# A change to a kernel

A Trainium2 kernel in raw Bass. Each change is traced through the code before it is run; then its result is given, and at the end why.

## The inputs

The reference program's inputs, by name, type and shape:

~~~text
x: float32 [8, 256, 128]
ctx_1024: float32 [8, 512, 128]
mask_BxS2_ff1: float32 [8, 512]
mask_BxS2_bf1: bool [8, 512]
L0_xattn_Wq: float32 [128, 128]
L0_xattn_bq: float32 [128]
L0_xattn_Wk: float32 [128, 128]
L0_xattn_bk: float32 [128]
L0_xattn_Wv: float32 [128, 128]
L0_xattn_bv: float32 [128]
L0_xattn_Wo: float32 [128, 128]
L0_xattn_bo: float32 [128]
L0_xattn_g0: float32 [128]
L0_xattn_b0: float32 [128]
L0_xattn_g1: float32 [128]
L0_xattn_b1: float32 [128]
L0_ffn_wqkv: float32 [2, 128, 1536]
L0_ffn_q_scale: float32 [2, 64]
L0_ffn_k_scale: float32 [2, 64]
L0_ffn_wo: float32 [2, 512, 128]
L0_ffn_ln_g: float32 [2, 128]
L0_ffn_ln_b: float32 [2, 128]
L0_ffn_w1: float32 [2, 128, 682]
L0_ffn_b1: float32 [2, 682]
L0_ffn_w2: float32 [2, 341, 128]
L0_ffn_b2: float32 [2, 128]
L1_xattn_Wq: float32 [128, 128]
L1_xattn_bq: float32 [128]
L1_xattn_Wk: float32 [128, 128]
L1_xattn_bk: float32 [128]
L1_xattn_Wv: float32 [128, 128]
L1_xattn_bv: float32 [128]
L1_xattn_Wo: float32 [128, 128]
L1_xattn_bo: float32 [128]
L1_ffn_sg: float32 [352, 128]
L1_ffn_su: float32 [352, 128]
L1_ffn_sd: float32 [128, 352]
L1_ffn_rg: float32 [7, 352, 128]
L1_ffn_ru: float32 [7, 352, 128]
L1_ffn_rd: float32 [7, 128, 352]
L1_ffn_wr: float32 [7, 128]
L1_ffn_rb: float32 [7]
L2_xattn_router_w: float32 [1, 128]
L2_xattn_q_w: float32 [128, 128]
L2_xattn_kv_w: float32 [256, 128]
L2_xattn_out_w: float32 [128, 128]
L2_ffn_Wr: float32 [128, 8]
L2_ffn_Wg: float32 [8, 128, 256]
L2_ffn_Wu: float32 [8, 128, 256]
L2_ffn_Wd: float32 [8, 256, 128]
L2_ffn_Sg: float32 [128, 256]
L2_ffn_Su: float32 [128, 256]
L2_ffn_Sd: float32 [256, 128]
L3_xattn_Wq: float32 [128, 1024]
L3_xattn_bq: float32 [1024]
L3_xattn_Wk: float32 [128, 1024]
L3_xattn_bk: float32 [1024]
L3_xattn_Wv: float32 [128, 1024]
L3_xattn_bv: float32 [1024]
L3_xattn_Wo: float32 [1024, 128]
L3_xattn_bo: float32 [128]
L3_ffn_ln1_w: float32 [128]
L3_ffn_ln1_b: float32 [128]
L3_ffn_ln2_w: float32 [128]
L3_ffn_ln2_b: float32 [128]
L3_ffn_conv_w: float32 [128, 1, 3]
L3_ffn_attn_w: float32 [128, 384]
L3_ffn_proj_w: float32 [128, 128]
L3_ffn_router_w: float32 [128, 4]
L3_ffn_expert_wv: float32 [4, 128, 1024]
L3_ffn_expert_proj: float32 [4, 512, 128]
~~~

## The kernel

This version passes the check below. Parts that the changes do not touch are left out, as marked.

~~~python
from contextlib import ExitStack
import concourse.bass as bass
from concourse import mybir
ds = bass.ds
F32 = mybir.dt.float32
BF16 = mybir.dt.bfloat16
I32 = mybir.dt.int32
U8 = mybir.dt.uint8
ALU = mybir.AluOpType
ACT = mybir.ActivationFunctionType
AX_X = mybir.AxisListType.X
AX_XY = mybir.AxisListType.XY
P = 128
B = 8
S = 256
SK = 512
C = 128
TOK = B * S
TILES = TOK // P
QT = S // P
KT = SK // P
GROUP = 512
GROUPS = TOK // GROUP
GT = GROUP // P
L0_HEADS, L0F_HEADS, L1_HEADS, L2_HEADS, L3_HEADS, L3F_HEADS = 8, 8, 16, 16, 16, 16
WIDE = 64
L0F_HID = 341
L1F_EXPERTS, L1F_HID = 7, 352
L2F_EXPERTS, L2F_HID = 8, 256
L3F_EXPERTS, L3F_HID = 4, 512
# ... lines 31 to 36 stand in the diff
CHUNKS_L0F = L0F_HEADS * WIDE // P
def pieces(n):
    return [(a, min(P, n - a)) for a in range(0, n, P)]
XW = {
    "L0x": [("wq", C), ("wq_plain", C), ("wk", C), ("wv", C), ("wo", C), ("bq", 1), ("bk", 1), ("bq_row", C), ("bv_row", C),
            ("bo_row", C), ("g0_row", C), ("b0_row", C), ("g1_row", C), ("b1_row", C), ("g0", 1), ("b0", 1)],
    "L1x": [("wq", C), ("wk", C), ("wv", C), ("wo", C), ("bq", 1), ("bk", 1), ("bv_row", C), ("bo_row", C)],
    "L2x": [("wq", C), ("wk", C), ("wv", C), ("wo", C), ("router_wide", P), ("l2_ropeq", QT * C),
            ("l2_ropek", SK), ("own_head", L2_HEADS // 2), ("lane", 1), ("earlier", QT * S)],
    "L3x": [("wq", CHUNKS_L3 * C), ("wk", CHUNKS_L3 * C), ("wv", CHUNKS_L3 * C), ("wo", CHUNKS_L3 * C),
            ("bq", CHUNKS_L3), ("bk", CHUNKS_L3), ("bv", CHUNKS_L3), ("bo_row", C)],
}
FW = {
    "L0f": [(n + str(d), c) for d in (0, 1) for n, c in (
        ("wqkv", 3 * CHUNKS_L0F * C), ("wo", CHUNKS_L0F * C), ("w1", 2 * L0F_HID), ("w2", 3 * C), ("qs_row", WIDE),
        ("ks_row", WIDE), ("g", 1), ("b", 1), ("b1", 6), ("b2_row", C))]
           + [("band", QT * S), ("xq_cos", QT * WIDE), ("xq_sin", QT * WIDE),
              ("xk_cos", QT * WIDE), ("xk_sin", QT * WIDE)],
    "L1f": [("experts", L1F_EXPERTS * (2 * L1F_HID + 3 * C)), ("gate", L1F_HID), ("up", L1F_HID), ("down", 3 * C),
            ("router", L1F_EXPERTS), ("rb_row", L1F_EXPERTS)],
    "L2f": [("experts", L2F_EXPERTS * (2 * L2F_HID + 2 * C)), ("gate", L2F_HID), ("up", L2F_HID), ("down", 2 * C),
            ("router", L2F_EXPERTS)],
    "L3f": [("experts", L3F_EXPERTS * (2 * L3F_HID + 4 * C)), ("wq", C), ("wqr", C), ("wk", C),
            ("wkr", C), ("wv", C), ("wo", C), ("conv", 3), ("g1", 1), ("b1", 1), ("g2", 1), ("b2", 1), ("g2_row", C),
            ("b2_row", C), ("router", L3F_EXPERTS), ("causal", QT * S), ("l3f_cos", 2 * S), ("l3f_sin", 2 * S)],
}
CW = [("ident", P), ("before", 64), ("above", P), ("full", TILES), ("order", 48), ("home", 2 * TILES)]
def most_tiles(experts, keep):
    return (keep * TOK + experts * (P - 1)) // P
def width(table):
    return sum(n for _, n in table)
def views(tile, table):
    out, at = {}, 0
    for name, n in table:
        out[name] = tile[:, at:at + n]
        at += n
    return out
def row(ap, *counts):
    for _ in counts:
        ap = ap.unsqueeze(1)
    return ap.broadcast_to([P, *counts, ap.shape[-1]])
def each(ap, n):
    return ap.unsqueeze(len(ap.shape)).broadcast_to([*ap.shape, n])
class Steps:
    def __init__(self, eng, sem, base=0):
        self.eng, self.sem, self.base, self.n = eng, sem, base, 0
    def done(self, ins):
        ins.then_inc(self.sem, 1)
        self.n += 1
        self.eng.wait_ge(self.sem, self.base + self.n)
class Memory:
    def __init__(self, nc, ctx):
        def sb(name, shape, dt=F32):
            return ctx.enter_context(nc.sbuf_tensor(name, shape, dt))
        self.x = sb("x", [P, TILES, C])
        self.xn = sb("xn", [P, TILES, C])
        self.h = sb("h", [P, TILES, C])
        self.o = sb("o", [P, TILES, C])
        self.hT = sb("hT", [P, TOK])
        self.ctxT = sb("ctxT", [P, B * SK])
# ... lines 97 to 127 left out
    def hold_wide(self, nc, ctx, tag):
        def sb(name, shape, dt=F32):
            return ctx.enter_context(nc.sbuf_tensor(f"{tag}_{name}", shape, dt))
# ... lines 131 to 141 left out
        self.total = sb("total", [P, 16, 2])
        self.inverse = sb("inverse", [P, 16, 2])
        self.o_now = sb("o_now", [P, C])
        q = self.qT[:, :, :].rearrange("p c n -> p (c n)")
        self.qk = q[:, 0:SK + S]
        self.qk_rest = q[:, SK + S:2 * (SK + S)]
        self.qk_part = sb("qk_part", [P, 3, SK + S], BF16)
        self.v_narrow = sb("v_narrow", [P, 2, KT, C])
        self.kS = self.kT[:, :, :].rearrange("p c n -> p (c n)").bitcast(BF16).rearrange(
            "p (two c n) -> p two c n", two=2, n=SK)
        self.qS = self.v[:, :, :].rearrange("p c n -> p (c n)").bitcast(BF16).rearrange(
            "p (two h n) -> p two h n", two=2, n=S)
        self.allowed = self.ctx_now[:, 0:QT * S // 2].bitcast(BF16).rearrange("p (t k) -> p t k", t=QT)
        self.pS = ps("pS", [P, 2, 1024])
        self.pT = ps("pT", [P, 2, 512])
        self.pO = ps("pO", [P, 2, 2, P])
        self.pG = ps("pG", [P, 512])
        self.banks = self.pS[:, :, :].rearrange("p a (b n) -> p (a b) n", b=2)
    def hold_routed(self, nc, ctx, tag, experts, keep):
        def sb(name, shape, dt=F32):
            return ctx.enter_context(nc.sbuf_tensor(f"{tag}_{name}", shape, dt))
        def ps(name, shape):
            return ctx.enter_context(nc.psum_tensor(f"{tag}_{name}", shape, F32))
        self.staged = sb("staged", [P, keep, TILES, ROW])
        self.arrived = sb("arrived", [P, RING, ROW])
        self.tokT = sb("tokens_turned", [P, 2, P])
        self.fired = sb("fired", [P, 2, 512])
        self.hid = sb("hidden", [P, 2, 512])
        self.hidT = sb("hidden_turned", [P, 2, 512])
        self.leaving = sb("leaving", [P, RING, C])
        self.back = sb("back", [P, keep, TILES, C])
        self.gated = sb("gated", [P, 2, 512])
        self.shared = sb("shared", [P, 2, 512])
        self.chosen = sb("chosen", [P, keep, TILES, experts])
        self.part = sb("part", [P, keep, TILES, experts])
        self.share = sb("share", [P, keep, TILES])
        self.slot = sb("slot", [P, keep, TILES], I32)
        self.member = sb("member", [P, TILES + 1, experts], BF16)
        self.filled = sb("filled", [P, experts, TILES])
        self.tiles_of = sb("tiles_of", [P, experts])
        self.first_parts = sb("first_parts", [P, experts, experts])
        self.first = sb("first", [P, experts])
        self.last = sb("last", [1, experts])
        self.passed = sb("passed", [1, most_tiles(experts, keep), experts])
        self.owner = sb("owner", [1, most_tiles(experts, keep)])
        self.table = sb("table", [1, most_tiles(experts, keep)], I32)
        self.pS = ps("pS", [P, 2, 1024])
        self.pT = ps("pT", [P, 2, 512])
        self.pO = ps("pO", [P, 512])
        self.pG = ps("pG", [P, 512])
        self.banks = self.pS[:, :, :].rearrange("p a (b n) -> p (a b) n", b=2)
    def hold_local(self, nc, ctx, tag):
        def sb(name, shape, dt=F32):
            return ctx.enter_context(nc.sbuf_tensor(f"{tag}_{name}", shape, dt))
        def ps(name, shape):
            return ctx.enter_context(nc.psum_tensor(f"{tag}_{name}", shape, F32))
        self.qT = sb("qT", [P, 2, CHUNKS_L0F, S])
        self.kT = sb("kT", [P, 2, CHUNKS_L0F, S])
        self.v = sb("v", [P, 3, QT, L0F_HEADS * WIDE])
        self.prob = sb("prob", [P, 3, 2, 3 * P])
        self.probT = sb("probT", [P, 2, 2, 3 * P])
        self.oT = sb("o_turned", [P, 2, CHUNKS_L0F, S])
# ... lines 204 to 209 stand in the diff
        self.inverse = sb("inverse", [P, 3, 2, QT])
        self.pS = ps("pS", [P, 2, 512])
        self.pT = ps("pT", [P, 2, 512])
        self.pO = ps("pO", [P, 512])
        self.pG = ps("pG", [P, 3, 512])
    def hold_chosen(self, nc, ctx, tag):
        def sb(name, shape, dt=F32):
            return ctx.enter_context(nc.sbuf_tensor(f"{tag}_{name}", shape, dt))
        def ps(name, shape):
            return ctx.enter_context(nc.psum_tensor(f"{tag}_{name}", shape, F32))
        pairs = L2_HEADS // 2
        self.kT = sb("kT", [P, 2, SK])
        self.q_block = sb("q_block", [P, 2, pairs // 2, 2 * L2_CAP])
        self.v = sb("v", [P, 2, KT, C])
        self.prob = sb("prob", [P, 2, 2, SK])
        self.probT = sb("probT", [P, 2, 2, SK])
        self.top = sb("row_top", [P, 2, 2])
        self.total = sb("row_total", [P, 2, pairs])
        self.inverse = sb("inverse", [P, pairs])
        self.o_pair = sb("o_pair", [P, 2, C])
        self.pS = ps("pS", [P, 4, SK])
        self.pT = ps("pT", [P, 2, 512])
        self.pO = ps("pO", [P, 512])
        self.pG = ps("pG", [P, 512])
    def hold_pairs(self, nc, ctx, tag):
        def sb(name, shape, dt=F32):
            return ctx.enter_context(nc.sbuf_tensor(f"{tag}_{name}", shape, dt))
        def ps(name, shape):
            return ctx.enter_context(nc.psum_tensor(f"{tag}_{name}", shape, F32))
        self.kT = sb("kT", [P, 3, SK])
        self.qT = sb("qT", [P, 3, S])
        self.v = sb("v", [P, 5, KT, P])
        self.prob = sb("prob", [P, 2, 2, QT, SK])
        self.probT = sb("probT", [P, 2, 2, KT, S])
        self.oT = sb("o_turned", [P, 2, CHUNKS_L3, S])
        self.mask_now = sb("mask_now", [P, 2, SK])
        self.top = sb("row_top", [P, 2, 2, QT])
        self.total = sb("row_total", [P, 2, 2, QT])
        self.inverse = sb("inverse", [P, 2, 2, QT])
        self.pS = ps("pS", [P, 4, SK])
        self.pT = ps("pT", [P, 2, 512])
        self.pO = ps("pO", [P, 512])
        self.pG = ps("pG", [P, 512])
    def hold_causal(self, nc, ctx, tag):
        def sb(name, shape, dt=F32):
            return ctx.enter_context(nc.sbuf_tensor(f"{tag}_{name}", shape, dt))
        def ps(name, shape):
            return ctx.enter_context(nc.psum_tensor(f"{tag}_{name}", shape, F32))
        quads = L3F_HEADS // 4
        self.kqS = sb("stacks", [P, 3, L3F_HEADS // 2, 2, S], BF16)
        self.prob = sb("prob_by_key", [P, 3, 3, 4 * P])
        self.v = sb("value_ones", [P, 2, QT, L3F_HEADS, C // L3F_HEADS + 1])
        self.top = sb("row_top", [P, 3, 8])
        self.top_part = sb("top_part", [P, 3, 16], BF16)
        self.top_earlier = sb("top_earlier", [P, 4])
        self.top_row = sb("top_row", [8, 3, S], BF16)
        self.inverse = sb("inverse", [P, QT, L3F_HEADS])
        self.qk = sb("qk_flat", [P, 2 * S])
        self.qk_rest = sb("qk_rest", [P, 2 * S])
        self.qk_part = sb("qk_part", [P, 2, 6, S], BF16)
# ... lines 270 to 277 left out
        def sb(name, shape, dt=F32):
            return ctx.enter_context(nc.sbuf_tensor(f"{tag}_{name}", shape, dt))
# ... lines 280 to 303 left out
    def sem(self, name):
        s = self.nc.alloc_semaphore(f"{self.name}_{name}")
        self.sems.append(s)
        return s
# ... lines 308 to 317 left out
class Normalization:
    def __init__(self, ph, tag=""):
        self.measured = ph.sem(tag + "measured")
        self.varied = ph.sem(tag + "varied")
        self.rooted = ph.sem(tag + "rooted")
        self.inverted = ph.sem(tag + "inverted")
# ... lines 324 to 326 left out
    def act(self, act, m, n, src, dst):
        act.wait_ge(self.varied, n)
        act.activation(m.std[:, :], m.var[:, :], ACT.Sqrt).then_inc(self.rooted, 1)
# ... lines 330 to 347 left out
    def rescale(self, dve, m, n, src, dst, eps):
        dve.tensor_scalar(m.var[:, :], m.moments[:, :, 1], eps, None, ALU.add).then_inc(self.varied, 1)
        dve.wait_ge(self.rooted, n)
        dve.reciprocal(m.rstd[:, :], m.std[:, :]).then_inc(self.inverted, 1)
        dve.wait_ge(self.inverted, n)
# ... lines 353 to 407 left out
def prepare(nc, m, name, mask=None):
    with Phase(nc, name + "_prepare") as ph:
        norm = Normalization(ph)
# ... lines 411 to 421 left out
        def _(dve):
            norm.dve(dve, m, 1, m.x, m.xn, 1e-5)
            if mask is not None:
                dve.wait_ge(loaded, 16)
                split_mask(Steps(dve, steps), dve, m)
# ... lines 427 to 430 left out
        def _(act):
            norm.act(act, m, 1, m.x, m.xn)
# ... lines 433 to 436 left out
        def _(pe):
            for g in (0, 2, 1, 3):
                pe.wait_ge(norm.low if g < 2 else norm.high, g % 2 + 1)
# ... lines 440 to 584 left out
def cross_phase(nc, m, name, w, heads, lag, lead, values_at, warm=0, with_q=False, mask=False, fetch=None):
    dh = C // heads
    scale = 1.0 / float(C if with_q else dh) ** 0.5
    with Phase(nc, name) as ph:
# ... lines 589 to 733 left out
        def _(dve):
            dve.memset(m.kS[:, 0, :, :], 1.0).then_inc(a.constant, 1)
            for j in a.slots:
# ... lines 737 to 771 left out
                if back is not None:
                    b, t = back
                    dve.wait_ge(a.o_turned, QT * b + t + 1)
                    dve.reciprocal(m.inverse[:, t, :], sums()[:, :, dh]).then_inc(a.o_inverted, 1)
# ... lines 776 to 807 left out
def l0_xattn_finish(nc, m, w):
    with Phase(nc, "L0x_finish") as ph:
        turned, copied, projected, biased = (ph.sem(n) for n in ("turned", "copied", "projected", "biased"))
        low_scaled, high_scaled, summed, scaled, kept = (ph.sem(n) for n in (
            "low_scaled", "high_scaled", "summed", "scaled", "kept"))
# ... lines 813 to 817 left out
        def _(dve):
# ... lines 819 to 824 left out
            for i, g in enumerate(order):
# ... lines 826 to 834 left out
                dve.scalar_tensor_tensor(out=wide(out), in0=wide(out), scalar=0.0, in1=wide(here),
                                         op0=ALU.max, op1=ALU.add).then_inc(summed, 1)
                dve.wait_ge(summed, i + 1)
# ... lines 838 to 892 left out
def xattn_finish(nc, m, name, w, x, bias=True):
    with Phase(nc, name + "_finish") as ph:
        steps, turned, copied, projected = (ph.sem(n) for n in ("steps", "turned", "copied", "projected"))
        @ph.block.vector
        def _(dve):
            st = Steps(dve, steps)
# ... lines 899 to 920 left out
def key_mask_phase(nc, m, name, mask):
    n = B * SK // P
    with Phase(nc, name + "_mask") as ph:
# ... lines 924 to 945 left out
        def _(dve):
            st = Steps(dve, steps)
# ... lines 948 to 950 left out
            st.done(dve.reciprocal(m.mask_rest[:, 0, :], m.mask_in[:, :]))
# ... lines 952 to 955 left out
def moe_phase(nc, m, name, x, experts, sizes, func, biases, row_bias=None, residual=None):
# ... lines 957 to 959 left out
    with Phase(nc, name) as ph:
# ... lines 961 to 1004 left out
        def _(dve):
            st = Steps(dve, biased)
# ... lines 1007 to 1032 left out
class Dispatch:
# ... lines 1034 to 1066 left out
    def rank_dve(self, dve, m, st):
# ... lines 1068 to 1073 left out
        if self.softmax:
# ... lines 1075 to 1078 left out
            st.done(dve.reciprocal(m.rstd[:, :], m.var[:, :]))
            st.done(dve.tensor_tensor(p, p, each(m.rstd[:, :], E), ALU.mult))
        other = p.unsqueeze(2).broadcast_to([P, TILES, E, E])
        before = m.k["before"].rearrange("p (e f) -> p e f", f=8)[:, 0:E, 0:E].unsqueeze(1).broadcast_to([P, TILES, E, E])
# ... lines 1083 to 1088 left out
        for k in range(self.keep):
            last = dve.tensor_scalar(m.chosen[:, k], rank, float(k), None, ALU.is_equal)
        st.done(last)
    def share_dve(self, dve, m, st):
# ... lines 1093 to 1098 left out
        st.done(dve.reciprocal(m.rstd[:, :], m.sum[:, :]))
        st.done(dve.tensor_tensor(m.staged[:, :, :, SHARE], m.share[:, :, :],
                                  m.rstd[:, :].unsqueeze(1).broadcast_to([P, self.keep, TILES]), ALU.mult))
    def place_dve(self, dve, m, st):
# ... lines 1103 to 1106 left out
        before = m.k["before"].rearrange("p (e f) -> p e f", f=8)[:, 0:E, 0:E]
# ... lines 1108 to 1110 left out
        st.done(dve.scalar_tensor_tensor(out=place, in0=row(m.first[:, :], TILES), scalar=float(P),
# ... lines 1112 to 1118 left out
    def list_dve(self, dve, m, st, tiles):
# ... lines 1120 to 1124 left out
        dve.tensor_scalar(m.table[:, :], m.owner[:, :], E - 1.0, float(self.stride), ALU.min,
# ... lines 1126 to 1133 left out
def routed_phase(nc, m, name, mail, w, src, hidden, bias=None, softmax=True, eps=None, shared=False, residual=None, fetch=None):
# ... lines 1135 to 1149 left out
    with Phase(nc, name) as ph:
# ... lines 1151 to 1178 left out
        def _(pool):
            pool.tensor_copy(m.staged[:, :, :, ID].bitcast(I32),
# ... lines 1181 to 1189 left out
            for j in range(J):
                pool.wait_ge(answered, j + 1)
                pool.indirect_dma_start(
                    out=mail.answer[:, :],
                    out_offset=bass.IndirectOffsetOnAxis(ap=m.arrived[:, j % RING, ID:SHARE].bitcast(I32), axis=0),
# ... lines 1195 to 1290 left out
        def _(dve):
# ... lines 1292 to 1320 left out
            st = Steps(dve, route.steps)
# ... lines 1322 to 1356 left out
def affine_phase(nc, m, name, src, dst, scale, shift, back=False, columns=None):
    with Phase(nc, name) as ph:
        steps, turned, copied = ph.sem("steps"), ph.sem("turned"), ph.sem("copied")
        norm = Normalization(ph)
# ... lines 1361 to 1363 left out
        def _(dve):
            st = Steps(dve, steps)
# ... lines 1366 to 1368 left out
            norm.dve(dve, m, 1, src, dst, 1e-5)
            if scale is not None:
                norm.scale_dve(dve, m, 1, st, dst[:, :, :], scale, shift)
# ... lines 1372 to 1379 left out
        def _(act):
            if back:
                turn_out_act(act, m, flat, turned, copied)
            norm.act(act, m, 1, src, dst)
            for g in (0, 2):
                act.wait_ge(turned, first + g + 1)
                if columns is None:
                    act.activation(m.hT[:, g * 512:(g + 1) * 512], m.banks[:, g, :], ACT.Copy)
                else:
                    act.activation(m.hT[:, g * 512:(g + 1) * 512], m.banks[:, g, :], ACT.Identity,
                                   scale=columns[0], bias=columns[1])
        @ph.block.tensor
        def _(pe):
            if back:
                turn_pe(pe, m, m.hT[:, :].rearrange("p (t c) -> p t c", c=P), turned)
            if scale is None:
                norm.wait(pe, 1)
            else:
                pe.wait_ge(steps, 2)
            turn_pe(pe, m, dst, turned)
def shift_phase(nc, m, name, y, w=None, turn_cos=None, turn_sin=None):
    half = C // 2
    with Phase(nc, name) as ph:
        turned, cleared = ph.sem("turned"), ph.sem("cleared")
        shifted = m.hT[half:C, :].rearrange("p (b s) -> p b s", s=S)
        @ph.block.gpsimd
        def _(pool):
            pool.memset(shifted[:, :, 0:1], 0.0).then_inc(cleared, 1)
            pool.wait_ge(cleared, 1)
            if w is not None:
                for n, (scale, cos, sin) in enumerate(((w["qs_row"], "xq_cos", "xq_sin"),
                                                       (w["ks_row"], "xk_cos", "xk_sin"))):
                    c = w[cos].rearrange("p (t d) -> p t d", d=WIDE)
                    s = w[sin].rearrange("p (t d) -> p t d", d=WIDE)
                    at = slice(2 * n, 2 * n + 2)
                    h = WIDE // 2
                    pool.tensor_tensor(turn_cos[:, at, :], c, row(scale, QT), ALU.mult)
                    pool.tensor_tensor(turn_sin[:, at, 0:h], s[:, :, 0:h], row(scale[:, h:WIDE], QT), ALU.mult)
                    pool.tensor_tensor(turn_sin[:, at, h:WIDE], s[:, :, h:WIDE], row(scale[:, 0:h], QT), ALU.mult)
        @ph.block.tensor
        def _(pe):
            turn_pe(pe, m, y, turned)
        def move(g, copy):
            bank = m.banks[:, g, :].rearrange("p (b s) -> p b s", s=S)
            copy(m.hT[0:half, g * 512:(g + 1) * 512], m.banks[0:half, g, :])
            copy(shifted[:, 2 * g:2 * g + 2, 1:S], bank[half:C, :, 0:S - 1])
        @ph.block.scalar
        def _(act):
            for g in (0, 2):
                act.wait_ge(turned, g + 1)
                move(g, lambda dst, src: act.activation(dst, src, ACT.Copy))
        @ph.block.vector
        def _(dve):
            for g in (1, 3):
                dve.wait_ge(turned, g + 1)
                move(g, lambda dst, src: dve.tensor_copy(dst, src))
class Bands:
    START = 2
    def __init__(self, ph):
        self.count = B * CHUNKS_L0F
        self.slots = range(-13, self.count + 8)
# ... lines 1441 to 1447 stand in the diff
        self.taken_q, self.taken_k = ph.sem("taken_q"), ph.sem("taken_k")
        self.made_v, self.taken_v = ph.sem("made_v"), ph.sem("taken_v")
        self.scored, self.topped, self.exped = ph.sem("scored"), ph.sem("topped"), ph.sem("exped")
        self.reversed, self.normed = ph.sem("reversed"), ph.sem("normed")
        self.turned, self.first_copied, self.second_copied = (ph.sem(n) for n in ("turned", "first_copied", "second_copied"))
        self.weighed, self.weighed_out = ph.sem("weighed"), ph.sem("weighed_out")
        self.projected, self.added = ph.sem("projected"), ph.sem("added")
    def is_pair(self, u):
        return 0 <= u < self.count
    def where(self, u):
        return divmod(u, CHUNKS_L0F)
    def tile_at(self, slot, firsts):
        for t, first in enumerate(firsts):
            b, late = divmod(slot - first, CHUNKS_L0F)
            if late == 0 and 0 <= b < B:
                return b, t
        return None
def local_phase(nc, m, name, w, y, turn_cos, turn_sin, fetch=None):
    CH, W = CHUNKS_L0F, CHUNKS_L0F * P
    h = WIDE // 2
    MAKE, ROTATE, MEASURE, JOIN = (-13, -12), (-12, -11), (-10, -9), (-10, -9)
    INVERT, DIVIDE, TURN, VALUE, OUT = (-8,), (-7, -6), (-3, -2), (-3, -2), (8, 11)
    with Phase(nc, name) as ph:
        a = Bands(ph)
        fetch_sync(ph, fetch)
        nth = lambda b, t: QT * b + t + 1
        bankq, bankk, bankv = (m.pG[:, n, :] for n in range(3))
        rotating = [wide(r).rearrange("p (t a n) -> p t a n", t=QT, n=W) for r in (m.h, m.o, m.sel)]
        swapped = m.key_mask[:, :].bitcast(F32).rearrange("p (t a n) -> p t a n", t=QT, n=W)
        first, second = slice(0, P), slice(P + WIDE, 3 * P)
        prob = lambda u: m.prob[:, u % 3, :, :]
        probT = lambda u, i: m.probT[:, u % 2, i, :]
        band = (w["band"][:, 0:P], w["band"][:, S + WIDE:2 * S])
        def by_head(ap):
            return ap.rearrange("p a (h d) -> p a h d", d=WIDE)
        @ph.block.gpsimd
        def _(pool):
            pool.memset(m.prob[:, :, :, P:P + WIDE].rearrange("p u i n -> p (u i) n"), 0.0).then_inc(a.blanked, 1)
            for j in a.slots:
                at = a.tile_at(j, ROTATE)
                if at is not None and at[0] >= a.START:
                    b, t = at
                    pool.wait_ge(a.taken_raw, nth(b, t))
                    pool.wait_ge(a.summed, nth(b - 1, t))
                    raw = m.raw[:, t].rearrange("p a n -> p (a n)")
                    pool.tensor_tensor(m.squares[:, t, :], raw, raw, ALU.mult).then_inc(a.squared, 1)
                at = a.tile_at(j, JOIN)
                if at is not None:
                    b, t = at
                    pool.wait_ge(a.rotated, nth(b, t))
                    here = rotating[b % 3][:, t]
                    pool.tensor_tensor(here, here, swapped[:, t], ALU.add).then_inc(a.joined, 1)
                u = j - 1
                if a.is_pair(u):
                    pool.wait_ge(a.reversed, u + 1)
                    pool.tensor_tensor(prob(u)[:, :, first], prob(u)[:, :, first],
                                       each(m.inverse[:, u % 3, :, 0], P), ALU.mult)
                    pool.tensor_tensor(prob(u)[:, :, second], prob(u)[:, :, second],
                                       each(m.inverse[:, u % 3, :, 1], P + WIDE), ALU.mult).then_inc(a.normed, 1)
                at = a.tile_at(j, DIVIDE)
                if at is not None:
                    b, t = at
                    pool.wait_ge(a.inverted, b + 1)
                    pool.wait_ge(a.joined, nth(b, t))
                    heads = rotating[b % 3][:, t].rearrange("p a (h d) -> p (a h) d", d=WIDE)
                    pool.tensor_tensor(heads, heads, each(m.inv_norm[:, t, :], WIDE), ALU.mult).then_inc(a.divided, 1)
        @ph.block.tensor
        def _(pe):
# ... lines 1516 to 1536 left out
            for j in a.slots:
                if a.is_pair(j):
                    b, c = a.where(j)
                    if c == 0:
                        pe.wait_ge(a.taken_q, nth(b, 1))
                        pe.wait_ge(a.taken_k, nth(b, 1))
# ... lines 1543 to 1545 left out
                at = a.tile_at(j, MAKE)
                if at is not None:
# ... lines 1548 to 1554 left out
                    free_qk = ((a.taken_raw, nth(b, t)),)
                at = a.tile_at(j, TURN)
                if at is not None:
# ... lines 1558 to 1560 left out
                    pe.wait_ge(a.divided, nth(b, t))
# ... lines 1562 to 1566 left out
                    free_qk = ((a.taken_q, nth(b, t)), (a.taken_k, nth(b, t)))
# ... lines 1568 to 1578 left out
                at = a.tile_at(j, VALUE)
                if at is not None:
# ... lines 1581 to 1585 left out
                    free_v = (a.taken_v, nth(b, t))
                at = a.tile_at(j, OUT)
                if at is not None:
                    b, t = at
                    pe.wait_ge(*free_v)
                    pe.wait_ge(a.weighed_out, CH * (b + 1))
                    for c in range(CH):
                        last = pe.matmul(bankv[:, 0:C], m.oT[:, b % 2, c, t * P:(t + 1) * P],
                                         w["wo"][:, c * C:(c + 1) * C], start=c == 0, stop=c == CH - 1)
                    last.then_inc(a.projected, 1)
                    free_v = (a.added, nth(b, t))
                u = j - 3
                if a.is_pair(u):
                    b, c = a.where(u)
                    pe.wait_ge(a.first_copied, u + 1)
                    pe.wait_ge(a.second_copied, u + 1)
                    pe.wait_ge(a.taken_v, nth(b, 1))
                    if u > 0:
                        pe.wait_ge(a.weighed_out, u)
                    weigh(u)
        @ph.block.scalar
        def _(act):
            for j in a.slots:
                u = j - 3
                if a.is_pair(u):
                    act.wait_ge(a.turned, u + 1)
                    if u >= 2:
                        act.wait_ge(a.weighed, u - 1)
                    act.activation(probT(u, 0), m.pT[:, 0, 0:3 * P], ACT.Copy).then_inc(a.first_copied, 1)
                u = j - 4
                if a.is_pair(u):
                    b, c = a.where(u)
                    act.wait_ge(a.weighed, u + 1)
                    if b >= 2:
                        act.wait_ge(a.projected, QT * (b - 1))
                    act.activation(m.oT[:, b % 2, c, :], m.pO[:, 0:S], ACT.Copy).then_inc(a.weighed_out, 1)
                if a.is_pair(j):
                    for t, part in enumerate((first, second)):
                        for i in range(2):
                            act.wait_ge(a.topped, 4 * j + 2 * t + i + 1)
                            act.activation(prob(j)[:, i, part], prob(j)[:, i, part], ACT.Exp, scale=-1.0,
                                           bias=m.top[:, j % 3, i, t:t + 1],
                                           accum_out=m.total[:, j % 3, i, t:t + 1]).then_inc(a.exped, 1)
                at = a.tile_at(j, MAKE)
                if at is not None:
                    b, t = at
                    act.wait_ge(a.made_qk, nth(b, t))
                    if b > a.START:
                        act.wait_ge(a.squared, nth(b - 1 - a.START, t))
                    if b > 0:
                        act.wait_ge(a.rotated, nth(b - 1, t))
                    if 0 < b < a.START:
                        act.wait_ge(a.summed, nth(b - 1, t))
                    for n, bank in enumerate((bankq, bankk)):
                        last = act.activation(m.raw[:, t, n, :], bank, ACT.Copy)
                        if b < a.START:
                            last = act.activation(m.squares[:, t, n * W:(n + 1) * W], bank, ACT.Square)
                    last.then_inc(a.taken_raw, 1)
                at = a.tile_at(j, TURN)
                if at is not None:
                    b, t = at
                    act.wait_ge(a.turned_qk, nth(b, t))
                    if b >= 2:
# ... lines 1649 to 1661 stand in the diff
                    act.wait_ge(a.made_v, nth(b, t))
                    if b >= 3:
                        act.wait_ge(a.weighed, CH * (b - 2))
                    act.activation(m.v[:, b % 3, t, :], bankv, ACT.Copy).then_inc(a.taken_v, 1)
        @ph.block.vector
        def _(dve):
            for j in a.slots:
                u = j - 1
                if a.is_pair(u):
                    dve.wait_ge(a.exped, 4 * (u + 1))
                    dve.reciprocal(m.inverse[:, u % 3, :, :], m.total[:, u % 3, :, :]).then_inc(a.reversed, 1)
                u = j - 3
                if a.is_pair(u):
                    dve.wait_ge(a.turned, u + 1)
                    if u >= 2:
                        dve.wait_ge(a.weighed, u - 1)
                    dve.tensor_copy(probT(u, 1), m.pT[:, 1, 0:3 * P]).then_inc(a.second_copied, 1)
                if a.is_pair(j):
                    dve.wait_ge(a.scored, j + 1)
                    if j == 0:
                        dve.wait_ge(a.blanked, 1)
                    if j >= 3:
                        dve.wait_ge(a.turned, j - 2)
                    for t, part in enumerate((first, second)):
                        for i in range(2):
                            place = slice(0, P) if t == 0 else slice(P, 2 * P + WIDE)
                            dve.tensor_tensor_reduce(prob(j)[:, i, part], m.pS[:, i, place], band[t], -1.0, 3.0e38,
                                                     ALU.add, ALU.min,
                                                     accum_out=m.top[:, j % 3, i, t:t + 1]).then_inc(a.topped, 1)
                turn = a.tile_at(j, ROTATE)
                if turn is not None:
                    b, t = turn
                    dve.wait_ge(a.taken_raw, nth(b, t))
                    if b >= 3:
                        dve.wait_ge(a.turned_qk, nth(b - 3, t))
                    qk, out, sw = by_head(m.raw[:, t]), by_head(rotating[b % 3][:, t]), by_head(swapped[:, t])
                    at = slice(t, 4, 2)
                    cos = turn_cos[:, at, :].unsqueeze(2).broadcast_to([P, 2, L0F_HEADS, WIDE])
                    sin = turn_sin[:, at, :].unsqueeze(2).broadcast_to([P, 2, L0F_HEADS, WIDE])
                    dve.tensor_tensor(out, qk, cos, ALU.mult)
                if turn is not None:
                    if b > 0:
                        dve.wait_ge(a.joined, nth(b - 1, t))
                    dve.tensor_tensor(sw[:, :, :, 0:h], qk[:, :, :, h:WIDE], sin[:, :, :, 0:h], ALU.mult)
                    dve.tensor_tensor(sw[:, :, :, h:WIDE], qk[:, :, :, 0:h], sin[:, :, :, h:WIDE],
                                      ALU.mult).then_inc(a.rotated, 1)
                at = a.tile_at(j, MEASURE)
                if at is not None:
                    b, t = at
                    if b < a.START:
                        dve.wait_ge(a.taken_raw, nth(b, t))
                    else:
                        dve.wait_ge(a.squared, nth(b - a.START, t))
                    if b > 0:
                        dve.wait_ge(a.inverted, b)
                    dve.tensor_reduce(m.norm[:, t, :], m.squares[:, t, :].rearrange("p (n d) -> p n d", d=WIDE), AX_X,
                                      ALU.add).then_inc(a.summed, 1)
# ... lines 1719 to 1728 stand in the diff
                    dve.wait_ge(a.turned_qk, nth(b, t))
                    if b >= 2:
                        dve.wait_ge(a.scored, CH * (b - 1))
                    dve.tensor_copy(m.qT[:, b % 2, :, t * P:(t + 1) * P],
                                    bankq.rearrange("p (c n) -> p c n", n=P)).then_inc(a.taken_q, 1)
                at = a.tile_at(j, OUT)
                if at is not None:
                    b, t = at
                    dve.wait_ge(a.projected, nth(b, t))
                    here = y[:, b * QT + t, :]
                    dve.tensor_tensor(here, here, bankv[:, 0:C], ALU.add).then_inc(a.added, 1)
def l0_ffn(nc, m, w, fetch, blanks):
    free = max(width(XW["L0x"]), width(XW["L1x"]))
    turn = m.xw[:, free:free + 8 * WIDE].rearrange("p (s n d) -> p s n d", s=2, d=WIDE)
    with ExitStack() as held:
        m.hold_wide(nc, held, "V0")
        prepare(nc, m, "L0f")
    for d in range(2):
        wd = {n[:-1]: v for n, v in w.items() if n.endswith(str(d))}
        wd.update({n: w[n] for n in ("band", "xq_cos", "xq_sin", "xk_cos", "xk_sin")})
        with ExitStack() as held:
            m.hold_wide(nc, held, f"V{2 * d + 1}")
            shift_phase(nc, m, f"L0f{d}_shift", m.xn, wd, turn[:, 0], turn[:, 1])
        with ExitStack() as held:
            m.hold_local(nc, held, f"L0f{d}")
            local_phase(nc, m, f"L0f{d}_attend", wd, m.xn, turn[:, 0], turn[:, 1], fetch if d == 0 else blanks)
        with ExitStack() as held:
            m.hold_wide(nc, held, f"V{2 * d + 2}")
            shift_phase(nc, m, f"L0f{d}_shift2", m.xn)
            affine_phase(nc, m, f"L0f{d}_norm", m.o, m.o, None, None, back=True, columns=(wd["g"], wd["b"]))
            cut = pieces(L0F_HID)
            value = lambda i: wd["w1"][:, cut[i][0]:sum(cut[i])]
            gate = lambda i: wd["w1"][:, L0F_HID + cut[i][0]:L0F_HID + sum(cut[i])]
            down = lambda i: wd["w2"][0:cut[i][1], i * C:(i + 1) * C]
            moe_phase(nc, m, f"L0f{d}_glu", m.x if d else m.xn, [(gate, value, down)], [n for _, n in cut], ACT.Gelu,
                      biases=(wd["b1"][:, 0:3], wd["b1"][:, 3:6]), row_bias=wd["b2_row"],
                      residual=m.xn if d else None)
def select_phase(nc, m, w, sel, selT):
    with Phase(nc, "L2x_select") as ph:
        (steps, spread, spread_out, owned, tied, over_pool, over_dve, counted, picked, turned, first_out, second_out,
         queries) = (ph.sem(n) for n in ("steps", "spread", "spread_out", "owned", "tied", "over_pool", "over_dve", "counted",
                                         "picked", "turned", "first_out", "second_out", "queries"))
        scores = wide(m.o)
        flags = m.kT[:, :, :].rearrange("p c n -> p (c n)").bitcast(BF16).rearrange("p (k b t i) -> p k b t i", k=2, b=B, t=QT)
        over, tie = flags[:, 0], flags[:, 1]
        product = m.v[:, :, :].rearrange("p c n -> p (c n)")[:, 0:TOK].rearrange("p (t c) -> p t c", c=P)
        ident = m.k["ident"].unsqueeze(1).broadcast_to([P, TILES, P])
        earlier = w["earlier"].rearrange("p (t i) -> p t i", t=QT)
        counts = [m.pT[:, 0, :], m.pT[:, 1, :], m.pO[:, :, :, :].rearrange("p a b n -> p (a b n)"), m.pG[:, :]]
        POOLED = 4
        def larger(eng, b, t):
            return eng.tensor_scalar(over[:, b, t, :], scores[:, b * S:(b + 1) * S], m.route[:, QT * b + t:QT * b + t + 1], None,
                                     ALU.is_lt)
        @ph.block.tensor
        def _(pe):
            for g in range(4):
                pe.matmul(m.banks[:, g, :], w["router_wide"], m.hT[:, g * 512:(g + 1) * 512], start=True,
                          stop=True).then_inc(spread, 1)
            pe.wait_ge(spread_out, 4)
            for g in range(4):
# ... lines 1789 to 1816 left out
        def _(dve):
            st = Steps(dve, steps)
# ... lines 1819 to 1850 left out
class Chosen:
    UNITS = L2_HEADS // 4
    def __init__(self, ph):
# ... lines 1854 to 1861 left out
        self.weighed, self.inverted, self.normed = ph.sem("weighed"), ph.sem("inverted"), ph.sem("normed")
# ... lines 1863 to 1868 left out
def chosen_phase(nc, m, w, sel, selT, fetch):
    KEYS, QUERIES, VALUES, NORM, SCATTER = -4, -3, -2, 6, 7
    dh = C // L2_HEADS
    with Phase(nc, "L2x_attend") as ph:
# ... lines 1873 to 1948 left out
        def _(act):
            for j in a.slots:
# ... lines 1951 to 1956 left out
                if a.is_unit(j):
# ... lines 1958 to 1960 left out
                    if i == 0 and b >= 2:
                        act.wait_ge(a.inverted, b - 1)
                    for h in range(2):
                        act.wait_ge(a.topped, 2 * j + h + 1)
                        pair = i + h * a.UNITS
                        act.activation(m.prob[:, j % 2, h, :], m.pS[:, 2 * (j % 2) + h, :], ACT.Exp,
                                       bias=m.top[:, j % 2, h:h + 1],
                                       accum_out=m.total[:, b % 2, pair:pair + 1]).then_inc(a.exped, 1)
# ... lines 1969 to 1980 left out
        def _(dve):
            for j in a.slots:
# ... lines 1983 to 2011 left out
                if b is not None:
# ... lines 2013 to 2015 left out
                    dve.reciprocal(m.inverse[:, :], m.total[:, b % 2, :]).then_inc(a.inverted, 1)
                    dve.wait_ge(a.inverted, b + 1)
# ... lines 2018 to 2028 left out
def chosen_finish(nc, m, w):
    with Phase(nc, "L2x_finish") as ph:
# ... lines 2031 to 2040 left out
        def _(dve):
            st = Steps(dve, steps)
# ... lines 2043 to 2048 left out
class Pairs:
    AHEAD = 2
    def __init__(self, ph):
# ... lines 2052 to 2058 left out
        self.inverted, self.normed = ph.sem("inverted"), ph.sem("normed")
# ... lines 2060 to 2066 left out
def wide_cross_phase(nc, m, w, fetch):
    CH = CHUNKS_L3
    with Phase(nc, "L3x_attend") as ph:
# ... lines 2070 to 2076 left out
        def _(pool):
            for u in a.slots:
# ... lines 2079 to 2083 left out
                if a.is_pair(u):
                    for h in range(2):
                        pool.wait_ge(a.inverted, 2 * u + h + 1)
# ... lines 2087 to 2164 left out
        def _(act):
            def exponential(u, h, t):
                act.wait_ge(a.topped, 4 * u + 2 * t + h + 1)
                act.activation(prob(u, h, t), prob(u, h, t), ACT.Exp, scale=-1.0, bias=m.top[:, u % 2, h, t:t + 1],
                               accum_out=m.total[:, u % 2, h, t:t + 1]).then_inc(a.exped, 1)
# ... lines 2170 to 2206 left out
        def _(dve):
# ... lines 2208 to 2222 left out
            for u in a.slots:
# ... lines 2224 to 2235 left out
                if a.is_pair(u):
                    for h in range(2):
                        dve.wait_ge(a.exped, 4 * u + 3 + h)
                        dve.reciprocal(m.inverse[:, u % 2, h, :], m.total[:, u % 2, h, :]).then_inc(a.inverted, 1)
                if a.is_pair(u - 1):
                    take_high(u - 1, 0)
                if a.is_pair(n):
# ... lines 2243 to 2246 left out
                    dve.tensor_scalar(m.qT[:, n % 3, :], G[:, 0:S], w["bq"][:, c:c + 1], 1.0 / float(WIDE) ** 0.5,
# ... lines 2248 to 2282 left out
        at = half * (P // 2)
# ... lines 2284 to 2291 left out
        at = half * (P // 2) + a.rows
# ... lines 2293 to 2352 left out
def causal_phase(nc, m, w):
    with Phase(nc, "L3f_attend") as ph:
# ... lines 2355 to 2522 left out
        def _(dve):
# ... lines 2524 to 2526 left out
            for j in a.slots:
# ... lines 2528 to 2562 left out
                for t in range(QT):
                    b = a.batch_at(n, a.QUADS + 1 + t)
                    if b is not None:
                        dve.wait_ge(a.o_turned, QT * b + t + 1)
                        dve.reciprocal(m.inverse[:, t, :], sums[:, :, dh]).then_inc(a.o_inverted, 1)
# ... lines 2568 to 2585 left out
def l3_ffn_first(nc, m, w):
    with Phase(nc, "L3f_first") as ph:
        measured, varied, inverted, ratio, rooted = (ph.sem(n) for n in (
            "measured", "varied", "inverted_var", "ratio", "rooted"))
# ... lines 2590 to 2600 left out
        def _(dve):
# ... lines 2602 to 2611 left out
            dve.reciprocal(m.rstd[:, :], m.pair_var[:, 0, :]).then_inc(inverted, 1)
            dve.wait_ge(inverted, 1)
# ... lines 2614 to 2616 left out
            dve.wait_ge(rooted, 1)
            dve.reciprocal(rsqrt[:, :, :], std[:, :, :]).then_inc(rsqrt_made, 1)
# ... lines 2619 to 2648 left out
        def _(act):
            act.wait_ge(varied, 2)
            act.activation(std[:, :, :], m.pair_var[:, :, :], ACT.Sqrt).then_inc(rooted, 1)
# ... lines 2652 to 2681 left out
def l3_ffn_last(nc, m, w):
    with Phase(nc, "L3f_last") as ph:
        turned, copied, projected, added = (ph.sem(n) for n in ("turned", "copied", "projected", "added"))
        norm = Normalization(ph)
# ... lines 2686 to 2689 left out
        def _(pe):
# ... lines 2691 to 2698 left out
            for g in order:
                pe.wait_ge(norm.low if g < 2 else norm.high, g % 2 + 1)
# ... lines 2701 to 2704 left out
        def _(act):
# ... lines 2706 to 2708 left out
            norm.act(act, m, 1, m.xn, m.o)
# ... lines 2710 to 2713 left out
        def _(dve):
# ... lines 2715 to 2721 left out
            last.then_inc(norm.measured, 1)
            norm.settle(dve, m, 1, m.xn, m.o, 1e-5)
            for n, (ready, a) in enumerate(((norm.low, 0), (norm.high, half))):
# ... lines 2725 to 2830 left out
        return np.concatenate(full, axis=1)
# ... lines 2832 to 2926 left out
~~~

## The check

Each version is built for the chip and then run in the instruction-level simulator with its race detector on. The run must end, and the outputs must be finite and agree with the reference within bounds. A version can fail by a data race, a semaphore race, a deadlock, NaN or inf, wrong values, a read of memory that it has not written, or a refusal by the build. The simulator fills memory that was never written with NaN and refuses most reads of bytes that still belong to an earlier tile.

## Change 1, to the kernel above

~~~diff
--- before.py
+++ after.py
@@ -31,6 +31,8 @@
 ROW = C + 2
 ID, SHARE = C, C + 1
 RING = 8
+ROOT_GUESS, ROOT_ROUNDS = float(0x5f3759df), 3
+ROOT_STEPS = 3 * ROOT_ROUNDS + 2
 WARM = 4
 L2_CAP = 64
 CHUNKS_L3 = L3_HEADS * WIDE // P
@@ -204,6 +206,8 @@
         self.raw = sb("raw", [P, QT, 2, L0F_HEADS * WIDE])
         self.squares = sb("squares", [P, QT, 2 * L0F_HEADS * WIDE])
         self.norm = sb("norm", [P, QT, 2 * L0F_HEADS])
+        self.guess = sb("guess", [P, QT, 2 * L0F_HEADS])
+        self.square = sb("square", [P, QT, 2 * L0F_HEADS])
         self.inv_norm = sb("inv_norm", [P, QT, 2 * L0F_HEADS])
         self.top = sb("row_top", [P, 3, 2, QT])
         self.total = sb("row_total", [P, 3, 2, QT])
@@ -1441,7 +1445,7 @@
         self.blanked = ph.sem("blanked")
         self.made_qk, self.taken_raw = ph.sem("made_qk"), ph.sem("taken_raw")
         self.squared, self.rotated = ph.sem("squared"), ph.sem("rotated")
-        self.summed, self.rooted = ph.sem("summed"), ph.sem("rooted")
+        self.summed = ph.sem("summed")
         self.bounded, self.inverted = ph.sem("bounded"), ph.sem("inverted")
         self.joined, self.divided = ph.sem("joined"), ph.sem("divided")
         self.turned_qk = ph.sem("turned_qk")
@@ -1649,13 +1653,6 @@
                         act.wait_ge(a.scored, CH * (b - 1))
                     act.activation(m.kT[:, b % 2, :, t * P:(t + 1) * P], bankk.rearrange("p (c n) -> p c n", n=P),
                                    ACT.Copy).then_inc(a.taken_k, 1)
-                at = a.tile_at(j, MEASURE)
-                if at is not None and at[1] == 1:
-                    b = at[0]
-                    act.wait_ge(a.summed, nth(b, 1))
-                    if b > 0:
-                        act.wait_ge(a.divided, nth(b - 1, 1))
-                    act.activation(m.inv_norm[:, :, :], m.norm[:, :, :], ACT.Sqrt).then_inc(a.rooted, 1)
                 at = a.tile_at(j, VALUE)
                 if at is not None:
                     b, t = at
@@ -1719,10 +1716,22 @@
                 at = a.tile_at(j, INVERT)
                 if at is not None:
                     b = at[0]
-                    dve.wait_ge(a.rooted, b + 1)
-                    dve.tensor_scalar(m.norm[:, :, :], m.inv_norm[:, :, :], 1e-12, None, ALU.max).then_inc(a.bounded, 1)
-                    dve.wait_ge(a.bounded, b + 1)
-                    dve.reciprocal(m.inv_norm[:, :, :], m.norm[:, :, :]).then_inc(a.inverted, 1)
+                    dve.wait_ge(a.summed, nth(b, 1))
+                    root = Steps(dve, a.bounded, b * ROOT_STEPS)
+                    total, guess, square = m.norm[:, :, :], m.guess[:, :, :], m.square[:, :, :]
+                    root.done(dve.tensor_scalar(total, total, 1e-24, None, ALU.max))
+                    root.done(dve.tensor_scalar(guess.bitcast(I32), total.bitcast(I32), -0.5, ROOT_GUESS, ALU.mult, ALU.add))
+                    root.done(dve.tensor_scalar(total, total, -0.5, None, ALU.mult))
+                    for n in range(ROOT_ROUNDS):
+                        root.done(dve.tensor_tensor(square, guess, guess, ALU.mult))
+                        root.done(dve.tensor_tensor(square, square, total, ALU.mult))
+                        if n < ROOT_ROUNDS - 1:
+                            root.done(dve.scalar_tensor_tensor(out=guess, in0=square, scalar=1.5, in1=guess, op0=ALU.add,
+                                                               op1=ALU.mult))
+                    if b > 0:
+                        dve.wait_ge(a.divided, nth(b - 1, 1))
+                    dve.scalar_tensor_tensor(out=m.inv_norm[:, :, :], in0=square, scalar=1.5, in1=guess, op0=ALU.add,
+                                             op1=ALU.mult).then_inc(a.inverted, 1)
                 at = a.tile_at(j, TURN)
                 if at is not None:
                     b, t = at
~~~

### Trace

1. Hunks in order.
 - Constants: `ROOT_GUESS = float(0x5f3759df)`, `ROOT_ROUNDS = 3`, `ROOT_STEPS = 3 * 3 + 2 = 11`.
 - `hold_local`: new SBUF tensors `guess` and `square`, each [P, 2, 16] fp32, 128 bytes per partition.
 - `Bands`: semaphore `rooted` removed; `bounded` and `inverted` stay.
 - Scalar queue: the Sqrt block at `MEASURE` is removed, with its waits on `summed` and `divided` and its increment of `rooted`.
 - Vector queue at `INVERT`: max, reciprocal and one wait are replaced by a bit-level inverse-root guess and Newton rounds; `bounded` counts the steps.

2. Count of steps per batch. Before the loop there are three `root.done` calls. Rounds n=0 and n=1 make three each, and round n=2 makes two: 3 + 3 + 3 + 2 = 11. `ROOT_STEPS` is 11, so batch b starts at base 11b and ends at 11(b+1). For b=0 the waits run 1..11, for b=3 34..44, for b=7 78..88. Each wait is met only by the Vector queue's own increments, each issued after the previous wait. `bounded` shows no other user in the printed lines.

3. `rooted` removal. The printed waits on `a.rooted` were the Vector one and its increment was the Scalar one; both are gone. The remaining `rooted` names belong to `Normalization` and `l3_ffn_first`. Lines 1516 to 1585 of the tensor queue are partly left out; a Tensor wait on `a.rooted` there would be an attribute error, but that queue consumes `divided`, not the root.

4. Slots. `INVERT = (-8,)`, and `tile_at(slot, firsts)` with CH = 8*64//128 = 4 gives b = 0 at j=-8, b=1 at j=-4, b=7 at j=20. `at[1]` is 0, while `MEASURE = (-10, -9)` places both tiles earlier on the same queue, so `summed` reaches nth(b,1) = 2b+2 before the wait. Slots run to 32+7, so every batch is served.

5. Do the writes of `m.norm` race with anything? The readers and writers are now all Vector: `tensor_reduce` at MEASURE and the root steps. `dve.wait_ge(a.summed, nth(b, 1))` orders the reduce output before the in-place max. The next reduce, batch b+1 at j=4b-6, carries `if b > 0: dve.wait_ge(a.inverted, b)`, which with b+1 waits for inverted ≥ b+1, after the final instruction of batch b. `norm`'s last read is the second multiply of round 2, already waited through `bounded`. Closed.

6. `guess` and `square` across batches. The last `scalar_tensor_tensor` of batch b reads both and increments `inverted` without a wait directly behind. The following batch writes `guess` after step 1 and the MEASURE waits on `inverted` ≥ b+1 at j = 4b-6 and 4b-5, before INVERT at 4b-4. So that read is finished. `square` follows later still. Both are written before read in every batch. Closed.

7. `m.inv_norm` is written by the last instruction and read by Pool at DIVIDE, which does `pool.wait_ge(a.inverted, b + 1)`. Write-after-read: `dve.wait_ge(a.divided, nth(b - 1, 1))` stands before the write, the wait formerly carried by Scalar. Could it deadlock? For b=1 at j=-4, divided must reach 2. Pool's DIVIDE for batch 0 sits at j=-7 and -6, needing `inverted` ≥ 1 (Vector j=-8) and `joined` ≥ 2, whose JOIN sits at j=-10,-9 and needs `rotated` at Vector j=-12,-11. All earlier than j=-4. For later b, Pool before j=4b-6-4 also does `normed` for u=j-1: needs `reversed`, a Vector action of the same slot j, earlier than the Vector slot of the wait. Pool's squares need `taken_raw` and `summed` of earlier slots. No cycle from these.

8. Does removal of the Scalar wait break an ordering that others leaned on? Scalar's MAKE for 0<b<START waits on `summed`; later it waits on `squared`. At b=START=2, MAKE writes no `squares` (`if b < a.START`). Pool writes `squares` after `summed` ≥ nth(b-1,t). `taken_raw` and `made_qk` do not use the root. `raw` rewrites wait on `rotated` and, for b > START, on `squared` at nth(b-1-START,t); at b=3 that is nth(0,t), Pool's first count for batch 2. `squared` counts from batch 2, so this is the right entry. Closed without the removed block.

9. Semantics of the bit trick. `tensor_scalar(guess.bitcast(I32), total.bitcast(I32), -0.5, ROOT_GUESS, ALU.mult, ALU.add)`: an int32 input is converted to fp32. The Trainium skill's Vector page says compute is fp32 internally with integers converted, exact only below 2^24. Bits near 2^30 round to about 64 units, halved, and the sum near 1.6e9 rounds to 64 or 128 units. Float(0x5f3759df) itself rounds similarly. An error of about 128 in the mantissa is a relative 1.5e-5, far below the guess's own 3.4%. The result for total in [1e-24, large] lies between about 0x5f3759df - 0x3f800000 and 0x5f3759df - 0x0c.../2, a positive int32 under 2^31. Output conversion to int32 rounds or truncates harmlessly.

10. Is the operand legal? Immediates are fp32 whatever the other dtype. Both operands are 4-byte SBUF at 4-byte alignment. ALU mult and add are arithmetic, not bit-vector ops, so no raw-bit mode applies. The same builder form appears in the passing `list_dve` line with two ops. `bitcast` on a sliced contiguous AP is used in the base too. An I32 output from a float path is also present, in `m.table`.

11. Newton value. `total` becomes -0.5·x. Square: g², then -0.5·x·g², then (square + 1.5)·g. That is the correct formula. The third round's last step writes `inv_norm` instead of `guess`: three rounds in all. The errors go 3.4e-2, 1.7e-3, 4e-6, then about fp32 rounding. Matching `max(sqrt(n), 1e-12)` inverse: clamp 1e-24 squared equals 1e-12. 1e-24 is normal in fp32. At the clamp g≈1e12, g²=1e24, no overflow.

12. Neighbours in-place: each `root.done` waits before the next dependent read. The final instruction depends on `square` from the eleventh step, waited, and on `guess` from step 9, waited. After `inverted`, TURN reads `bankq`, not these. The Scalar queue lost its only Sqrt here; Exp, Copy and Square remain, which affects only table loads.

13. Space grows by 256 bytes per partition; small. The phase's semaphores drop by one.

14. Forecast: no fault stands. The riskiest new access is the overwrite of `inv_norm` while Pool may still divide; `dve.wait_ge(a.divided, nth(b - 1, 1))` closes it. The remaining risk is the int32 arithmetic rounding in the simulator, which Newton absorbs. A pass is expected.

Verdict before the run: it passes the check (chance of passing: 86 in 100).

### Result

The version passed the check. It also gave the right result on a Trainium2 chip.

## Why change 1 passed

A near version failed with a data race:

~~~text
RaceCondition: Single-core race (core 0)
READ(L0f0_norm) without proper synchronization with prior op WRITE(L0f0_norm) which is DVE instruction #352, but this READ is only synchronized with DVE instructions through #351.
Prior Instruction I-4841 : DVE TensorReduce wait:S[L0f0_attend_taken_raw]>=2 out=[dt.float32@L0f0_norm_set+16:[[32, 128], [1, 16]]] in=[dt.float32@L0f0_squares_set+1024:[[2048, 128], [64, 16], [1, 64]]] op=AluOpType.add axis=AxisListType.X  update:S[L0f0_attend_summed]++1
[cut]
~~~

From that version to this one:

~~~diff
--- before.py
+++ after.py
@@ -1717,4 +1717,5 @@
                 if at is not None:
                     b = at[0]
+                    dve.wait_ge(a.summed, nth(b, 1))
                     root = Steps(dve, a.bounded, b * ROOT_STEPS)
                     total, guess, square = m.norm[:, :, :], m.guess[:, :, :], m.square[:, :, :]
~~~

The root block's first instruction, `root.done(dve.tensor_scalar(total, total, 1e-24, None, ALU.max))`, reads `m.norm`, which `tensor_reduce` filled earlier on the same Vector queue. Before the change the order came by way of Scalar: it waited on `a.summed`, incremented `a.rooted`, and Vector waited on that. The change removes that chain, so Vector must wait for itself: `dve.wait_ge(a.summed, nth(b, 1))`.

The near version differs only by that line. Its message names the unsynchronised WRITE: `TensorReduce` with output at `norm_set+16` and wait `taken_raw>=2`, which is batch 0, tile 1. The reader is cut off; it is likely the max.

The rule: queue order on Vector does not make a read after a write safe. The message applies it, and the Trainium skill's Vector page states it of the chip, where the pipeline drain is no data fence. The near version on a chip: not run.

The other new order holds too: `dve.wait_ge(a.divided, nth(b - 1, 1))` keeps `inv_norm` until Pool has divided, and every other step is waited through `bounded`, 11 per batch.

The trace in hindsight. The forecast was right. Step 5 decided it: the `summed` wait orders the reduce before the in-place max, exactly what the near version lacked.
Step 1, "one wait are replaced": two `dve.wait_ge` go, on `rooted` and `bounded`.
Step 9, "the sum near 1.6e9": for a total near 1 it is about 1.065e9, spaced by 64. "0x0c.../2": the bits of 1e-24 are about 0x179abe15, so the halved term is about 0x0bcd5f0a.
Step 11, "1e-24 squared equals 1e-12": its square root is 1e-12.
None of these moves the verdict. Step 3 left unseen Tensor lines open; the pass settles that, and step 14's doubt about int32 rounding, which the chip run settles too.

To carry over. When a change moves work from another engine onto Vector, and Vector produced its input, check that the wait once carried by the removed cross-engine handshake is replaced by a wait that covers the producer, here on its own semaphore, or by an explicit drain, since Vector queue order does not cover a read after a write.
